# Layer 3 of the GNN kernel: log-softmax and output store reworked into five groups of node tiles inside the last aggregation

A Trainium2 kernel in raw Bass, reviewed for correctness before it was run.

## The reference

~~~python
import numpy as np
import jax
import jax.numpy as jnp
def _softmax(x, axis=-1):
    return jax.nn.softmax(x, axis=axis)
def _gelu(x):
    return jax.nn.gelu(x, approximate=True)
def _silu(x):
    return jax.nn.silu(x)
def _sigmoid(x):
    return jax.nn.sigmoid(x)
def _layernorm(x, axis=-1, eps=1e-05):
    m = jnp.mean(x, axis=axis, keepdims=True)
    v = jnp.var(x, axis=axis, keepdims=True)
    return (x - m) / jnp.sqrt(v + eps)
def _scatter_add(tgt, idx, src, axis=0):
    return tgt.at[idx].add(src)
def _segment_sum(src, seg, n):
    return jax.ops.segment_sum(src, seg, n)
kernel_name = 'mk_gnn_preln_d4_gnn_r32_41b06c'
def setup_inputs(seed: int=0):
    np.random.seed(seed)
    _w = jnp.asarray
    def _rec_inputs():
        import jax
        import jax.numpy as jnp
        _gk = jax.random.key(seed)
        x = -0.0001006 + 1 * jax.random.normal(jax.random.fold_in(_gk, 1), (3125, 96), jnp.float32)
        _s = jax.random.randint(jax.random.fold_in(_gk, 2), (50000,), 0, 3125, jnp.int32)
        _d = jax.random.randint(jax.random.fold_in(_gk, 3), (50000,), 0, 3125, jnp.int32)
        _loop = jnp.arange(3125, dtype=jnp.int32)
        src = jnp.concatenate([_s, _d, _loop])
        dst = jnp.concatenate([_d, _s, _loop])
        _o = jnp.argsort(dst, stable=True)
        src = src[_o]
        dst = dst[_o]
        edge_attr_64 = 0.000189758 + 1.00013 * jax.random.normal(jax.random.fold_in(_gk, 11), (103125, 64), jnp.float32)
        edge_weight = jax.random.uniform(jax.random.fold_in(_gk, 13), (103125,), jnp.float32, 0.0, 0.999998)
        return (x, src, dst, edge_attr_64, edge_weight)
    x, src, dst, edge_attr_64, edge_weight = _rec_inputs()
    def _L0_gnn_setup():
        import jax, jax.numpy as jnp
        import numpy as np
        K = 10
        ALPHA = 0.1
        BETA = 0.9
        N_NODES = 50000
        N_EDGES = 25000
        D_FEAT = 96
        key = jax.random.key(seed)
        k1, k2, k3 = jax.random.split(key, 3)
        x = jax.random.normal(k1, (N_NODES, D_FEAT), dtype=jnp.float32)
        row = jax.random.randint(k2, (N_EDGES,), 0, N_NODES, dtype=jnp.int64)
        col = jax.random.randint(k3, (N_EDGES,), 0, N_NODES, dtype=jnp.int64)
        edge_index = jnp.stack([row, col], axis=0)
        return {'x': x, 'edge_index': edge_index}
    _L0_gnn_all = _L0_gnn_setup()
    _L0_gnn_in = {k: v for k, v in _L0_gnn_all.items() if k in ()}
    del _L0_gnn_all
    def _L1_gnn_setup():
        import jax, jax.numpy as jnp
        import numpy as np
        N, E = (50000, 25000)
        NODE_DIM, EDGE_DIM = (96, 64)
        IN_DIM = 2 * NODE_DIM + EDGE_DIM
        key = jax.random.key(seed)
        k = jax.random.split(key, 7)
        h = jax.random.normal(k[0], (N, NODE_DIM), dtype=jnp.float32)
        edge_index = jax.random.randint(k[1], (2, E), 0, N, dtype=jnp.int64)
        edge_attr = jax.random.normal(k[2], (E, EDGE_DIM), dtype=jnp.float32)
        s = 1.0 / np.sqrt(IN_DIM)
        W_e = jax.random.uniform(k[3], (IN_DIM, NODE_DIM), jnp.float32, -s, s)
        b_e = jax.random.uniform(k[4], (NODE_DIM,), jnp.float32, -s, s)
        W_n = jax.random.uniform(k[5], (IN_DIM, NODE_DIM), jnp.float32, -s, s)
        b_n = jax.random.uniform(k[6], (NODE_DIM,), jnp.float32, -s, s)
        return {'h': h, 'edge_index': edge_index, 'edge_attr': edge_attr, 'W_e': W_e, 'b_e': b_e, 'W_n': W_n, 'b_n': b_n}
    _L1_gnn_all = _L1_gnn_setup()
    _L1_gnn_in = {k: v for k, v in _L1_gnn_all.items() if k in ('W_e', 'b_e', 'W_n', 'b_n')}
    del _L1_gnn_all
    def _L2_gnn_setup():
        import jax, jax.numpy as jnp
        import numpy as np
        EPS = 1e-05
        def _gcn_conv(x, edge_index, W, b):
            h = x @ W
            src, dst = (edge_index[0], edge_index[1])
            msgs = h[src]
            agg = jax.ops.segment_sum(msgs, dst, num_segments=x.shape[0])
            return agg + b
        def _graph_norm(x, weight, bias, mean_scale):
            mean = jnp.mean(x, axis=0, keepdims=True)
            xc = x - mean_scale * mean
            var = jnp.mean(xc * xc, axis=0, keepdims=True)
            return xc * jax.lax.rsqrt(var + EPS) * weight + bias
        key = jax.random.key(seed)
        ks = jax.random.split(key, 8)
        N, E, D = (50000, 25000, 96)
        x = jax.random.normal(ks[0], (N, D), dtype=jnp.float32)
        edge_index = jax.random.randint(ks[1], (2, E), 0, N, dtype=jnp.int32)
        s = 1.0 / np.sqrt(D)
        W1 = jax.random.normal(ks[2], (D, D), dtype=jnp.float32) * s
        b1 = jnp.zeros((D,), dtype=jnp.float32)
        W2 = jax.random.normal(ks[3], (D, D), dtype=jnp.float32) * s
        b2 = jnp.zeros((D,), dtype=jnp.float32)
        gn1_w = jnp.ones((D,), dtype=jnp.float32)
        gn1_b = jnp.zeros((D,), dtype=jnp.float32)
        gn1_a = jnp.ones((D,), dtype=jnp.float32)
        gn2_w = jnp.ones((D,), dtype=jnp.float32)
        gn2_b = jnp.zeros((D,), dtype=jnp.float32)
        gn2_a = jnp.ones((D,), dtype=jnp.float32)
        return {'x': x, 'edge_index': edge_index, 'W1': W1, 'b1': b1, 'W2': W2, 'b2': b2, 'gn1_w': gn1_w, 'gn1_b': gn1_b, 'gn1_a': gn1_a, 'gn2_w': gn2_w, 'gn2_b': gn2_b, 'gn2_a': gn2_a}
    _L2_gnn_all = _L2_gnn_setup()
    _L2_gnn_in = {k: v for k, v in _L2_gnn_all.items() if k in ('W1', 'b1', 'W2', 'b2', 'gn1_w', 'gn1_b', 'gn1_a', 'gn2_w', 'gn2_b', 'gn2_a')}
    del _L2_gnn_all
    def _L3_gnn_setup():
        import jax, jax.numpy as jnp
        import numpy as np
        N_NODES = 50000
        N_EDGES = 25000
        FEAT = 96
        def gcn_conv(x, edge_index, edge_weight, W, b, n_nodes):
            row, col = (edge_index[0], edge_index[1])
            loop = jnp.arange(n_nodes, dtype=edge_index.dtype)
            row = jnp.concatenate([row, loop])
            col = jnp.concatenate([col, loop])
            ew = jnp.concatenate([edge_weight, jnp.ones((n_nodes,), x.dtype)])
            deg = jax.ops.segment_sum(ew, col, num_segments=n_nodes)
            dinv = jnp.where(deg > 0, jax.lax.rsqrt(deg), jnp.zeros_like(deg))
            norm = dinv[row] * ew * dinv[col]
            h = x @ W
            msg = h[row] * norm[:, None]
            out = jax.ops.segment_sum(msg, col, num_segments=n_nodes)
            return out + b
        key = jax.random.key(seed)
        k = jax.random.split(key, 6)
        x = jax.random.normal(k[0], (N_NODES, FEAT), dtype=jnp.float32)
        edge_index = jax.random.randint(k[1], (2, N_EDGES), 0, N_NODES, dtype=jnp.int64)
        edge_weight = jax.random.uniform(k[2], (N_EDGES,), dtype=jnp.float32)
        s = 1.0 / np.sqrt(FEAT)
        W1 = jax.random.normal(k[3], (FEAT, FEAT), dtype=jnp.float32) * s
        W2 = jax.random.normal(k[4], (FEAT, FEAT), dtype=jnp.float32) * s
        b1 = jnp.zeros((FEAT,), dtype=jnp.float32)
        b2 = jnp.zeros((FEAT,), dtype=jnp.float32)
        return {'x': x, 'edge_index': edge_index, 'edge_weight': edge_weight, 'W1': W1, 'b1': b1, 'W2': W2, 'b2': b2}
    _L3_gnn_all = _L3_gnn_setup()
    _L3_gnn_in = {k: v for k, v in _L3_gnn_all.items() if k in ('W1', 'b1', 'W2', 'b2')}
    del _L3_gnn_all
    return {'x': x, 'src': src, 'dst': dst, 'edge_attr_64': edge_attr_64, 'edge_weight': edge_weight, 'L1_gnn_W_e': _L1_gnn_in['W_e'], 'L1_gnn_b_e': _L1_gnn_in['b_e'], 'L1_gnn_W_n': _L1_gnn_in['W_n'], 'L1_gnn_b_n': _L1_gnn_in['b_n'], 'L2_gnn_W1': _L2_gnn_in['W1'], 'L2_gnn_b1': _L2_gnn_in['b1'], 'L2_gnn_W2': _L2_gnn_in['W2'], 'L2_gnn_b2': _L2_gnn_in['b2'], 'L2_gnn_gn1_w': _L2_gnn_in['gn1_w'], 'L2_gnn_gn1_b': _L2_gnn_in['gn1_b'], 'L2_gnn_gn1_a': _L2_gnn_in['gn1_a'], 'L2_gnn_gn2_w': _L2_gnn_in['gn2_w'], 'L2_gnn_gn2_b': _L2_gnn_in['gn2_b'], 'L2_gnn_gn2_a': _L2_gnn_in['gn2_a'], 'L3_gnn_W1': _L3_gnn_in['W1'], 'L3_gnn_b1': _L3_gnn_in['b1'], 'L3_gnn_W2': _L3_gnn_in['W2'], 'L3_gnn_b2': _L3_gnn_in['b2']}
def reference(x, src, dst, edge_attr_64, edge_weight, L1_gnn_W_e, L1_gnn_b_e, L1_gnn_W_n, L1_gnn_b_n, L2_gnn_W1, L2_gnn_b1, L2_gnn_W2, L2_gnn_b2, L2_gnn_gn1_w, L2_gnn_gn1_b, L2_gnn_gn1_a, L2_gnn_gn2_w, L2_gnn_gn2_b, L2_gnn_gn2_a, L3_gnn_W1, L3_gnn_b1, L3_gnn_W2, L3_gnn_b2):
    import jax
    import jax.numpy as jnp
    def _L0_gnn_ref(x, edge_index):
        import jax, jax.numpy as jnp
        import numpy as np
        K = 10
        ALPHA = 0.1
        BETA = 0.9
        N_NODES = 50000
        N_EDGES = 25000
        D_FEAT = 96
        n = x.shape[0]
        row, col = (edge_index[0], edge_index[1])
        ones = jnp.ones((edge_index.shape[1],), dtype=x.dtype)
        deg_row = jnp.maximum(jax.ops.segment_sum(ones, row, num_segments=n), 1.0)
        deg_col = jnp.maximum(jax.ops.segment_sum(ones, col, num_segments=n), 1.0)
        w = jax.lax.rsqrt(deg_row[row] * deg_col[col])
        def spmm(feat):
            msg = feat[col] * w[:, None]
            return jax.ops.segment_sum(msg, row, num_segments=n)
        h = x
        out = h
        for _ in range(K):
            out = spmm(out) * BETA + h * ALPHA
        theta = BETA ** K + ALPHA * sum((BETA ** i for i in range(K)))
        return out / jnp.asarray(theta, dtype=x.dtype)
    def _L1_gnn_ref(h, edge_index, edge_attr, W_e, b_e, W_n, b_n):
        import jax, jax.numpy as jnp
        import numpy as np
        N, E = (50000, 25000)
        NODE_DIM, EDGE_DIM = (96, 64)
        IN_DIM = 2 * NODE_DIM + EDGE_DIM
        src, dst = (edge_index[0], edge_index[1])
        concat = jnp.concatenate([h[src], h[dst], edge_attr], axis=-1)
        gates = jax.nn.sigmoid(concat @ W_e + b_e)
        messages = jax.nn.softplus(concat @ W_n + b_n)
        gated = gates * messages
        n = h.shape[0]
        h_new = jax.ops.segment_sum(gated, dst, num_segments=n)
        edge_count = jax.ops.segment_sum(jnp.ones((dst.shape[0],), h.dtype), dst, num_segments=n)
        edge_count = jnp.clip(edge_count, 1.0, None)[:, None]
        return h + h_new / edge_count
    def _L2_gnn_ref(x, edge_index, W1, b1, W2, b2, gn1_w, gn1_b, gn1_a, gn2_w, gn2_b, gn2_a):
        import jax, jax.numpy as jnp
        import numpy as np
        EPS = 1e-05
        def _gcn_conv(x, edge_index, W, b):
            h = x @ W
            src, dst = (edge_index[0], edge_index[1])
            msgs = h[src]
            agg = jax.ops.segment_sum(msgs, dst, num_segments=x.shape[0])
            return agg + b
        def _graph_norm(x, weight, bias, mean_scale):
            mean = jnp.mean(x, axis=0, keepdims=True)
            xc = x - mean_scale * mean
            var = jnp.mean(xc * xc, axis=0, keepdims=True)
            return xc * jax.lax.rsqrt(var + EPS) * weight + bias
        identity = x
        h = _gcn_conv(x, edge_index, W1, b1)
        h = _graph_norm(h, gn1_w, gn1_b, gn1_a)
        h = jax.nn.relu(h)
        h = h + identity
        identity = h
        h2 = _gcn_conv(h, edge_index, W2, b2)
        h2 = _graph_norm(h2, gn2_w, gn2_b, gn2_a)
        h2 = jax.nn.relu(h2)
        h2 = h2 + identity
        return h2
    def _L3_gnn_ref(x, edge_index, edge_weight, W1, b1, W2, b2):
        import jax, jax.numpy as jnp
        import numpy as np
        N_NODES = 50000
        N_EDGES = 25000
        FEAT = 96
        def gcn_conv(x, edge_index, edge_weight, W, b, n_nodes):
            row, col = (edge_index[0], edge_index[1])
            loop = jnp.arange(n_nodes, dtype=edge_index.dtype)
            row = jnp.concatenate([row, loop])
            col = jnp.concatenate([col, loop])
            ew = jnp.concatenate([edge_weight, jnp.ones((n_nodes,), x.dtype)])
            deg = jax.ops.segment_sum(ew, col, num_segments=n_nodes)
            dinv = jnp.where(deg > 0, jax.lax.rsqrt(deg), jnp.zeros_like(deg))
            norm = dinv[row] * ew * dinv[col]
            h = x @ W
            msg = h[row] * norm[:, None]
            out = jax.ops.segment_sum(msg, col, num_segments=n_nodes)
            return out + b
        n = x.shape[0]
        h = gcn_conv(x, edge_index, edge_weight, W1, b1, n)
        h = jax.nn.relu(h)
        h = gcn_conv(h, edge_index, edge_weight, W2, b2, n)
        return jax.nn.log_softmax(h, axis=1)
    edge_index = jnp.stack([src, dst])
    h = jnp.maximum(_layernorm(x, axis=-1), 0.0)
    x = x + _L0_gnn_ref(h, edge_index)
    h = jnp.maximum(_layernorm(x, axis=-1), 0.0)
    x = x + _L1_gnn_ref(h, edge_index, edge_attr_64, L1_gnn_W_e, L1_gnn_b_e, L1_gnn_W_n, L1_gnn_b_n)
    h = jnp.maximum(_layernorm(x, axis=-1), 0.0)
    x = x + _L2_gnn_ref(h, edge_index, L2_gnn_W1, L2_gnn_b1, L2_gnn_W2, L2_gnn_b2, L2_gnn_gn1_w, L2_gnn_gn1_b, L2_gnn_gn1_a, L2_gnn_gn2_w, L2_gnn_gn2_b, L2_gnn_gn2_a)
    h = jnp.maximum(_layernorm(x, axis=-1), 0.0)
    x = x + _L3_gnn_ref(h, edge_index, edge_weight, L3_gnn_W1, L3_gnn_b1, L3_gnn_W2, L3_gnn_b2)
    return x
_drawn_inputs = setup_inputs
def setup_inputs(seed=0):
    import zlib
    import numpy as np
    out = dict(_drawn_inputs(seed))
    spreads = {'L2_gnn_b1': (0.0, 0.8),
     'L2_gnn_b2': (0.0, 0.8),
     'L2_gnn_gn1_w': (1.0, 0.2),
     'L2_gnn_gn1_b': (0.0, 0.33),
     'L2_gnn_gn1_a': (1.0, 0.2),
     'L2_gnn_gn2_w': (1.0, 0.2),
     'L2_gnn_gn2_b': (0.0, 0.339),
     'L2_gnn_gn2_a': (1.0, 0.2),
     'L3_gnn_b1': (0.0, 0.43),
     'L3_gnn_b2': (0.0, 0.271)}
    factors = {'edge_attr_64': 8.0, 'edge_weight': 8.0, 'L1_gnn_b_e': 8.0, 'L1_gnn_b_n': 8.0}
    for name, (base, spread) in spreads.items():
        noise = np.random.default_rng([zlib.crc32(name.encode()), seed]).standard_normal(out[name].shape)
        drawn = base * np.exp(spread * noise) if base else spread * noise
        out[name] = jnp.asarray(drawn.astype(out[name].dtype))
    for name, factor in factors.items():
        out[name] = (out[name] * factor).astype(out[name].dtype)
    return out
~~~

## The kernel before

This version passed the check below.

Parts that the change does not touch are left out, as marked.

~~~python
from contextlib import ExitStack
import concourse.bass as bass
from concourse import mybir
F32, F16, BF16 = mybir.dt.float32, mybir.dt.float16, mybir.dt.bfloat16
I32, I16 = mybir.dt.int32, mybir.dt.int16
ALU = mybir.AluOpType
ACT = mybir.ActivationFunctionType
AX = mybir.AxisListType
P = 128
N, D, E, DE = 3125, 96, 103125, 64
NT = -(-N // P)
NP = NT * P
LAST = N - (NT - 1) * P
ET = 896
EG = ET // P
WIN = 8
NW = NP // WIN
WPT = P // WIN
WC = WIN * NT
CH = 4
SE = 6
NO_NODE = 4000
QG = 5
TCLAMP = -(-E // P)
ETC = TCLAMP + 16
ETB = TCLAMP + CH
K_STEPS, ALPHA, BETA = 10, 0.1, 0.9
THETA = BETA ** K_STEPS + ALPHA * sum(BETA ** i for i in range(K_STEPS))
LN_EPS = 1e-5
USCALE = 64.0
RING = 5
EVAC0 = 7
TG = ((0, 7), (7, 13), (13, 19), (19, 25))
LOSCALE = 2048.0
class Scope:
    def __init__(self, nc, ctx, stage):
        self.nc, self.ctx, self.stage = nc, ctx, stage
    def sb(self, name, shape, dt):
        return self.ctx.enter_context(self.nc.sbuf_tensor(f"{self.stage}_{name}", shape, dt))
    def ps(self, name, shape, dt=F32):
        return self.ctx.enter_context(self.nc.psum_tensor(f"{self.stage}_{name}", shape, dt))
    def sem(self, name):
        return self.ctx.enter_context(self.nc.semaphore(f"{self.stage}_{name}"))
# ... lines 44 to 50 left out
def edge_ranges(nc, src_cols, dst_cols, dst_rows, w_cols, tab_d, row_d, key, smod, wpart):
    with ExitStack() as ctx:
# ... lines 53 to 125 left out
        def _(dve):
# ... lines 127 to 132 left out
            nc.vector.tensor_tensor(spread[:, 0, :, :], ident[:, :].unsqueeze(1).to_broadcast([P, EG, P]),
                                    least[:, :].unsqueeze(2).to_broadcast([P, EG, P]), ALU.mult).then_inc(s_diag, 1)
            do(nc.vector.tensor_reduce(most[:, :], rowsI[:, :, :], AX.X, ALU.max))
            nc.vector.tensor_tensor(spread[:, 1, :, :], ident[:, :].unsqueeze(1).to_broadcast([P, EG, P]),
                                    most[:, :].unsqueeze(2).to_broadcast([P, EG, P]), ALU.mult).then_inc(s_diag, 1)
            do(nc.vector.tensor_copy(rows16[:, :, :], rowsI[:, :, :]))
            dve.sem_inc(s_r16, 1)
# ... lines 140 to 162 left out
            do(nc.vector.tensor_copy(wpart[:, 0, :], weight[:, :]))
            do(nc.vector.tensor_tensor(left, weight[:, :], wpart[:, 0, :], ALU.subtract))
            do(nc.vector.tensor_copy(wpart[:, 1, :], left))
            do(nc.vector.tensor_tensor(left, left, wpart[:, 1, :], ALU.subtract))
            do(nc.vector.tensor_copy(wpart[:, 2, :], left))
def build_matrices(nc, tab_d, key, smod, wpart, CT, indeg, C_d, W_d):
    with ExitStack() as ctx:
# ... lines 170 to 176 left out
        M = m.sb("M", [P, 3, WC, CH], BF16)
        S = m.sb("S", [P, 3, 4, P, CH], BF16)
# ... lines 179 to 201 left out
        def window_range(eng, regs, b):
            why = "edge_ranges clamps the tables"
            return (nc.s_assert_within(eng.snap(regs[2 * b]), 0, TCLAMP, skip_runtime_bounds_check_because=why),
                    nc.s_assert_within(eng.snap(regs[2 * b + 1]), 1, TCLAMP + 1,
                                       skip_runtime_bounds_check_because=why))
# ... lines 207 to 230 left out
        def _(dve):
# ... lines 232 to 234 left out
            def operands(slot, w, t, keys, hots, made, n):
                nc.vector.tensor_scalar(kw[:, slot, :], key[:, bass.ds(t, CH)], wbase[:, bass.ds(w, 1)], 1000.0,
                                        ALU.subtract, ALU.min).then_inc(keys, 1)
                nc.vector.tensor_tensor(S[:, slot, 0, :, :], colsS[:, :, :],
                                        smod[:, bass.ds(t, CH)].unsqueeze(1).to_broadcast([P, P, CH]),
                                        ALU.is_equal).then_inc(hots, 1)
                dve.wait_ge(keys, n)
                nc.vector.tensor_tensor(M[:, slot, :, :], colsM[:, :, :],
                                        kw[:, slot, :].unsqueeze(1).to_broadcast([P, WC, CH]), ALU.is_equal)
                dve.wait_ge(hots, n)
                nc.vector.tensor_tensor(
                    S[:, slot, 1:4, :, :], S[:, slot, 0, :, :].unsqueeze(1).to_broadcast([P, 3, P, CH]),
                    wpart[:, :, bass.ds(t, CH)].unsqueeze(2).to_broadcast([P, 3, P, CH]),
                    ALU.mult).then_inc(made, 1)
            regs = [dve.alloc_register(f"dve_bound{r}") for r in range(8)]
# ... lines 250 to 266 left out
        def _(pe):
# ... lines 268 to 275 left out
            def products(slot, bank, tiles, first):
                for u in tiles:
                    for part in range(4):
                        out = win[:, bank, 0:WC] if part == 0 else win[:, bank, WC:2 * WC]
                        mm = pe.matmul(out, S[:, slot, part, :, u], M[:, slot, :, u],
                                       start=(first and u == 0 and part == 0),
                                       stop=(u == CH - 1 and part in (0, 3)), skip_group_check=True)
                return mm
            regs = [pe.alloc_register(f"pe_bound{r}") for r in range(8)]
            load_ranges(pe, regs, 0)
# ... lines 286 to 310 left out
        def _(act):
            act.preload_act_table(ACT.Copy)
            with act.Fori(0, NT) as j:
# ... lines 314 to 326 left out
                for g, (a, b) in enumerate(TG):
                    act.wait_ge(s_tp, j * len(TG) + g + 1)
                    nc.scalar.activation(CT[:, bass.ds(j, 1), a * P:b * P],
                                         tp[:, g, 0:b - a, :].rearrange("p k d -> p (k d)").unsqueeze(1), ACT.Copy,
                                         accum_out=indeg[:, bass.ds(j * len(TG) + g, 1)]).then_inc(s_ct, 1)
def layernorm_relu(nc, do, act_do, x, out, stat, scratch, eps=LN_EPS):
    mean, var, rstd = stat[:, 0, :], stat[:, 1, :], stat[:, 2, :]
    do(nc.vector.tensor_reduce(mean, x, AX.X, ALU.add))
    do(nc.vector.tensor_scalar(mean, mean, 1.0 / D, None, ALU.mult))
    do(nc.vector.tensor_tensor(out, x, mean.unsqueeze(2).to_broadcast([P, NT, D]), ALU.subtract))
    do(nc.vector.tensor_tensor(scratch, out, out, ALU.mult))
    do(nc.vector.tensor_reduce(var, scratch, AX.X, ALU.add))
    do(nc.vector.tensor_scalar(var, var, 1.0 / D, eps, ALU.mult, ALU.add))
    act_do()
    do(nc.vector.reciprocal(rstd, rstd))
    do(nc.vector.scalar_tensor_tensor(out, out, 0.0, rstd.unsqueeze(2).to_broadcast([P, NT, D]), ALU.max, ALU.mult))
def propagate(nc, x_in, CT, indeg, x_out_d):
    with ExitStack() as ctx:
# ... lines 345 to 348 left out
        U = m.sb("U", [P, 2, NT, 2, D], F16)
        one = m.sb("one", [P, 1], F16)
        stat = m.sb("stat", [P, 3, NT], F32)
        dc = m.sb("dc", [P, NT], F32)
        dr = m.sb("dr", [P, NT], F32)
# ... lines 354 to 371 left out
        s_d = m.sem("rests_made")
        s_fin = m.sem("x_updated")
        s_st = m.sem("x_stored")
        block = ctx.enter_context(nc.Block())
        @block.sync
        def _(sp):
            sp.dma_start(x[:, :, :], x_in.rearrange("(k p) f -> p k f", p=P)).then_inc(s_x, 16)
            sp.wait_ge(s_fin, NT)
            sp.dma_start(x_out_d.rearrange("(k p) f -> p k f", p=P), x[:, :, :]).then_inc(s_st, 16)
            sp.wait_ge(s_st, 16)
        @block.vector
        def _(dve):
            do = Chain(dve, s_v)
            def root(n):
                def wait():
                    dve.sem_inc(s_var, 1)
                    dve.wait_ge(s_root, n)
                return wait
            nc.vector.memset(one[:, :], 1.0).then_inc(s_one, 1)
            dve.wait_ge(s_x, 16)
            layernorm_relu(nc, do, root(1), x[:, :, :], h[:, :, :], stat, g[:, :, :])
            do(nc.vector.tensor_reduce(dc[:, :], indeg[:, :].rearrange("p (j g) -> p j g", g=len(TG)), AX.X, ALU.add))
            dve.wait_ge(s_deg, 1)
            do(nc.vector.tensor_scalar(dr[:, :], deg[:, 0:NT], 2.0, 1.0, ALU.mult, ALU.max))
            do(nc.vector.tensor_scalar(dc[:, :], dc[:, :], 2.0, 1.0, ALU.mult, ALU.max))
            root(3)()
            do(nc.vector.reciprocal(dc[:, :], dc[:, :]))
# ... lines 399 to 401 left out
            do(nc.vector.tensor_scalar(c[:, :], dr[:, :], 2.0 * BETA / USCALE / THETA, None, ALU.mult))
            do(nc.vector.tensor_tensor(g[:, :, :], h[:, :, :], gd[:, :].unsqueeze(2).to_broadcast([P, NT, D]), ALU.mult))
            do(nc.vector.scalar_tensor_tensor(x[:, :, :], h[:, :, :], ALPHA / THETA, x[:, :, :], ALU.mult, ALU.add))
            do(nc.vector.tensor_scalar(h[:, :, :], g[:, :, :], 1.0 / ALPHA, None, ALU.mult))
            do(nc.vector.tensor_copy(U[:, 0, :, 0, :], h[:, :, :]))
            do(nc.vector.tensor_tensor(h[:, :, :], h[:, :, :], U[:, 0, :, 0, :], ALU.subtract))
            do(nc.vector.tensor_scalar(U[:, 0, :, 1, :], h[:, :, :], LOSCALE, None, ALU.mult))
            dve.sem_inc(s_u, NT)
            def step(nxt, at, n):
                for k in range(NT):
# ... lines 412 to 414 left out
                    if nxt is None:
                        nc.vector.scalar_tensor_tensor(x[:, k, :], s[:, k % RING, :], c[:, k:k + 1], x[:, k, :],
                                                       ALU.mult, ALU.add).then_inc(s_fin, 1)
                        continue
                    nc.vector.scalar_tensor_tensor(v[:, k % RING, :], s[:, k % RING, :], a[:, k:k + 1], g[:, k, :],
                                                   ALU.mult, ALU.add).then_inc(s_new, 1)
                    dve.wait_ge(s_hi, n + k + 1)
                    nc.vector.tensor_tensor(d[:, k % RING, :], v[:, k % RING, :], U[:, nxt, k, 0, :], ALU.subtract).then_inc(s_d, 1)
            with dve.Fori(0, K_STEPS - 2, 2) as i:
                for b in range(2):
# ... lines 425 to 428 left out
        def _(act):
            act.wait_ge(s_var, 1)
            nc.scalar.sqrt(stat[:, 2, :], stat[:, 1, :]).then_inc(s_root, 1)
            act.wait_ge(s_var, 2)
            nc.scalar.sqrt(dc[:, :], dc[:, :]).then_inc(s_root, 1)
            nc.scalar.sqrt(dr[:, :], dr[:, :]).then_inc(s_root, 1)
            def step(nxt, n):
                for k in range(NT + 1):
                    if k < NT:
# ... lines 438 to 440 left out
                        if nxt is not None:
                            act.wait_ge(s_new, n + k + 1)
                            nc.scalar.activation(U[:, nxt, k, 0, :], v[:, k % RING, :], ACT.Copy).then_inc(s_hi, 1)
                    if k >= 1 and nxt is not None:
                        act.wait_ge(s_d, n + k)
                        nc.scalar.activation(U[:, nxt, k - 1, 1, :], d[:, (k - 1) % RING, :], ACT.Copy,
# ... lines 447 to 482 left out
def node_terms(nc, x_in, dst_cols, w_cols, We, be, Wn, bn, tab_d, P_d, x, Q3, start):
    D2 = 2 * D
    with ExitStack() as ctx:
        m = Scope(nc, ctx, "terms1")
        h = m.sb("h", [P, NT, D], F32)
        stat = m.sb("stat", [P, 3, NT], F32)
        rowno = m.sb("rowno", [P, P], F32)
        colno = m.sb("colno", [P, P], F32)
        ident = m.sb("ident", [P, P], F32)
        W = m.sb("W", [D, 2, D2], F32)
# ... lines 493 to 510 left out
        s_Q = m.sem("target_terms_out")
        s_st = m.sem("source_terms_stored")
        s_tab = m.sem("edge_tables_loaded")
        s_dst = m.sem("targets_loaded")
        block = ctx.enter_context(nc.Block())
        @block.sync
        def _(sp):
            sp.dma_start(x[:, :, :], x_in.rearrange("(k p) f -> p k f", p=P)).then_inc(s_x, 16)
            for i, (w, b) in enumerate(((We, be), (Wn, bn))):
                sp.dma_start(W[:, 0, i * D:(i + 1) * D], w[0:D, :]).then_inc(s_w, 16)
                sp.dma_start(W[:, 1, i * D:(i + 1) * D], w[D:2 * D, :]).then_inc(s_w, 16)
                sp.dma_start(bias[:, i * D:(i + 1) * D],
                             b.rearrange("(o f) -> o f", o=1).to_broadcast([P, D])).then_inc(s_w, 16)
            sp.dma_start(start.tab[:, :, :], tab_d[(QG - 1) * P:(QG - 1) * P + NT + 1, :].rearrange("(o q) b -> o q b", o=1)).then_inc(s_tab, 16)
            sp.dma_start(start.dstI[:, :], dst_cols).then_inc(s_dst, 16)
# ... lines 526 to 529 left out
            sp.wait_ge(s_P, NT)
            sp.dma_start(P_d.rearrange("(k p) f -> p k f", p=P), Pn[:, :, :]).then_inc(s_st, 16)
            sp.wait_ge(s_st, 16)
        @block.gpsimd
        def _(pool):
# ... lines 535 to 551 left out
        def _(dve):
# ... lines 553 to 558 left out
            dve.wait_ge(s_x, 16)
            layernorm_relu(nc, do, root, x[:, :, :], h[:, :, :], stat, Qf[:, :, 0:D])
            dve.sem_inc(s_h, 1)
            do(nc.vector.tensor_tensor(x[:, :, :], x[:, :, :], h[:, :, :], ALU.add))
            dve.wait_ge(s_w, 96)
            for k in range(NT):
                dve.wait_ge(s_P, k + 1)
                nc.vector.tensor_tensor(Qf[:, k, :], prod[:, k % 4, D2:2 * D2], bias[:, :], ALU.add).then_inc(s_Q, 1)
                if k % 5 == 4:
                    dve.wait_ge(s_Q, k + 1)
                    q = slice(k - 4, k + 1)
                    do(nc.vector.tensor_copy(Q3[:, q, 0, :], Qf[:, q, :]))
                    do(nc.vector.tensor_tensor(Qf[:, q, :], Qf[:, q, :], Q3[:, q, 0, :], ALU.subtract))
                    do(nc.vector.tensor_copy(Q3[:, q, 1, :], Qf[:, q, :]))
                    do(nc.vector.tensor_tensor(Qf[:, q, :], Qf[:, q, :], Q3[:, q, 1, :], ALU.subtract))
                    do(nc.vector.tensor_copy(Q3[:, q, 2, :], Qf[:, q, :]))
        @block.scalar
        def _(act):
            act.wait_ge(s_var, 1)
            nc.scalar.sqrt(stat[:, 2, :], stat[:, 1, :]).then_inc(s_root, 1)
            for k in range(NT + 1):
                if k < NT:
# ... lines 581 to 601 left out
def gated_edges(nc, x_in, src_cols, dst_cols, w_cols, attr, We, be, Wn, bn, tab_d, row_d, P_d, x, wdeg):
    D2 = 2 * D
    with ExitStack() as ctx:
# ... lines 605 to 618 left out
        R = m.sb("R", [P, 2, SE, D2], F32)
# ... lines 620 to 623 left out
        G = m.sb("G", [P, 2, SE, D + 2], F32)
# ... lines 625 to 639 left out
        s_abs = m.sem("magnitudes_made")
        s_e = m.sem("exponentials_made")
        s_l = m.sem("logarithms_made")
        s_ms = m.sem("gate_log_and_message_made")
# ... lines 644 to 649 left out
        def first_range(eng):
            regs = [eng.alloc_register(f"layer1_bound{r}_{eng.engine.name}") for r in range(2)]
            eng.load(regs, tab[0:1, 0:1, :])
            return regs
        def ranges(eng, regs, j):
            why = "edge_ranges clamps the tables"
            t0 = nc.s_assert_within(eng.snap(regs[0]), 0, TCLAMP, skip_runtime_bounds_check_because=why)
            end = nc.s_assert_within(eng.snap(regs[1]), 1, TCLAMP + 1, skip_runtime_bounds_check_because=why)
            eng.load(regs, tab[0:1, bass.ds(j + 1, 1), :])
            return t0, end
        @block.sync
        def _(sp):
# ... lines 662 to 664 left out
            with sp.Fori(0, NT) as j:
                t0, end = ranges(sp, bounds, j)
                with sp.Fori(t0, end, 2 * SE) as t:
                    p = sp.snap(n)
                    for h in range(2):
                        first = t + h * SE
                        sp.wait_ge(s_hT, p + h + 1)
                        sp.sem_inc(s_taken, 1)
                        sp.dma_start(rows[:, h, :], row_d[:, bass.ds(first * P, SE * P)].to_broadcast([P, SE * P])).then_inc(s_rows[h], 16)
                        sp.wait_ge(s_att, p + h + 1)
                        sp.sem_inc(s_taken, 1)
# ... lines 676 to 704 left out
        def _(dve):
# ... lines 706 to 718 left out
            def onehots(h, t, j):
                nc.vector.tensor_copy(G[:, h, :, D:D + 1], ew[:, bass.ds(t + h * SE, SE)].unsqueeze(2))
                nc.vector.tensor_tensor(hot[:, h, :, :],
                                        nodes[:, bass.ds(j * P, P)].unsqueeze(1).to_broadcast([P, SE, P]),
                                        dstF[:, bass.ds(t + h * SE, SE)].unsqueeze(2).to_broadcast([P, SE, P]),
                                        ALU.is_equal).then_inc(s_hot, 1)
            def add(h, p, arrived):
# ... lines 726 to 733 left out
            def logs(h, p):
                dve.wait_ge(s_l, p + 2)
                nc.vector.scalar_tensor_tensor(z[:, h, :, D:], z[:, h, :, D:], 0.0, y[:, h, :, D:],
                                               ALU.max, ALU.add)
                nc.vector.scalar_tensor_tensor(z[:, h, :, 0:D], z[:, h, :, 0:D], 0.0, y[:, h, :, 0:D],
                                               ALU.min, ALU.subtract).then_inc(s_ms, 1)
            def gated(h, p):
                dve.wait_ge(s_g, p + 3)
                nc.vector.tensor_tensor(G[:, h, :, 0:D], y[:, h, :, 0:D], z[:, h, :, D:],
                                        ALU.mult).then_inc(s_G, 1)
            def accumulate(h, p, j):
                dve.wait_ge(s_seg, p + 3)
                into = agg[:, bass.ds(j, 1), :]
                nc.vector.tensor_tensor(into, into, acc[h][:, 0:D + 2].unsqueeze(1), ALU.add).then_inc(s_acc, 1)
            bounds = first_range(dve)
            with dve.Fori(0, NT) as j:
# ... lines 750 to 779 left out
            do(nc.vector.tensor_copy(wdeg[:, :], agg[:, :, D]))
            do(nc.vector.tensor_scalar(cnt, agg[:, :, D + 1], 1.0, None, ALU.max))
            do(nc.vector.reciprocal(cnt, cnt))
            do(nc.vector.tensor_tensor(agg[:, :, 0:D], agg[:, :, 0:D], cnt.unsqueeze(2).to_broadcast([P, NT, D]), ALU.mult))
            do(nc.vector.tensor_tensor(x[:, :, :], x[:, :, :], agg[:, :, 0:D], ALU.add))
        @block.scalar
        def _(act):
# ... lines 787 to 791 left out
            def gates(h, p):
                act.wait_ge(s_ms, p + 2)
                nc.scalar.activation(y[:, h, :, 0:D], z[:, h, :, 0:D], ACT.Exp).then_inc(s_g, 1)
            def magnitude(h, p):
                act.wait_ge(s_add, p + 3)
                nc.scalar.activation(y[:, h, :, :], z[:, h, :, :], ACT.Abs).then_inc(s_abs, 1)
            def softplus(h, p):
                act.wait_ge(s_abs, p + 1)
                nc.scalar.activation(y[:, h, :, :], y[:, h, :, :], ACT.Exp, scale=-1.0).then_inc(s_e, 1)
                act.wait_ge(s_e, p + 1)
                nc.scalar.activation(y[:, h, :, :], y[:, h, :, :], ACT.Ln, bias=1.0).then_inc(s_l, 1)
            bounds = first_range(act)
            with act.Fori(0, NT) as j:
# ... lines 805 to 860 left out
def residual_gcn(nc, x, C_d, layers):
    with ExitStack() as ctx:
        m = Scope(nc, ctx, "layer2")
        C = m.sb("C", [P, NT, NT, P], F16)
        h = m.sb("h", [P, NT, D], F32)
        cv = m.sb("cv", [P, NT, D], F32)
        U = m.sb("U", [P, NT, 3, D], BF16)
        ident = m.sb("ident", [P, P], F32)
        mask = m.sb("mask", [P, 2, P], F32)
        W = m.sb("W", [D, 2, D], F32)
        vec = m.sb("vec", [P, 2, 4, D], F32)
        stat = m.sb("stat", [P, 3, NT], F32)
        hT = m.sb("hT", [D, 2, P], F32)
        rest = m.sb("rest", [P, 2, D], F32)
# ... lines 875 to 879 left out
        acc = m.ps("acc", [P, 4, 512])
        tot = tp[:, 2:4, :]
        s_par = m.sem("parameters_loaded")
        s_C = [m.sem(f"C_loaded{q}") for q in range(5)]
# ... lines 884 to 905 left out
        NL = len(layers)
        @block.sync
        def _(sp):
            for i, (w, b, gw, gb, ga) in enumerate(layers):
                sp.dma_start(W[:, i, :], w).then_inc(s_par, 16)
                for q, vct in enumerate((b, gw, gb, ga)):
                    sp.dma_start(vec[:, i, q, :], vct.rearrange("(o f) -> o f", o=1).to_broadcast([P, D])).then_inc(s_par, 16)
            for j in range(NT):
                sp.dma_start(C[:, j, :, :].rearrange("p k d -> p (k d)"), C_d[j, :, :]).then_inc(s_C[j // 5], 16)
# ... lines 915 to 921 left out
        def _(dve):
            do = Chain(dve, s_v)
            def root(n):
                def wait():
                    dve.sem_inc(s_var, 1)
                    dve.wait_ge(s_root, n)
                return wait
            dve.wait_ge(s_c, 2)
            do(nc.vector.tensor_tensor(ident[:, :], mask[:, 0, :], mask[:, 1, :], ALU.is_equal))
            do(nc.vector.memset(mask[:, 0, :], 1.0))
            nc.vector.tensor_scalar(mask[:, 1, :], mask[:, 1, :], float(LAST), None, ALU.is_lt).then_inc(s_id, 1)
            layernorm_relu(nc, do, root(1), x[:, :, :], h[:, :, :], stat, cv[:, :, :])
            dve.wait_ge(s_par, 16 * 5 * NL)
            for i in range(NL):
                base = i * NT
                dve.sem_inc(s_h, 1)
                for k in range(NT + 1):
                    if k < NT:
# ... lines 940 to 942 left out
                        nc.vector.tensor_tensor(rest[:, k % 2, :], tp[:, k % 4, P:P + D], U[:, k, 0, :],
                                                ALU.subtract).then_inc(s_r, 1)
                    if k >= 1:
                        dve.wait_ge(s_u1, base + k)
                        nc.vector.tensor_tensor(U[:, k - 1, 2, :], rest[:, (k - 1) % 2, :], U[:, k - 1, 1, :],
                                                ALU.subtract).then_inc(s_u2, 1)
                for j in range(NT):
                    dve.wait_ge(s_p2, base + j + 1)
# ... lines 951 to 955 left out
                dve.wait_ge(s_sum, i + 1)
                do(nc.vector.scalar_tensor_tensor(mu[:, :], tot[:, 0, 0:D], 1.0 / N, vec[:, i, 3, :], ALU.mult, ALU.mult))
                do(nc.vector.tensor_tensor(cv[:, :, :], cv[:, :, :], mu[:, :].unsqueeze(1).to_broadcast([P, NT, D]), ALU.subtract))
                dve.sem_inc(s_xc, 1)
                dve.wait_ge(s_sqs, (i + 1) * 5)
                do(nc.vector.tensor_scalar(mu[:, :], tot[:, 1, 0:D], 1.0 / N, LN_EPS, ALU.mult, ALU.add))
                root(2 + i)()
                do(nc.vector.reciprocal(sd[:, :], sd[:, :]))
                do(nc.vector.tensor_tensor(sd[:, :], sd[:, :], vec[:, i, 1, :], ALU.mult))
                do(nc.vector.tensor_tensor(cv[:, :, :], cv[:, :, :], sd[:, :].unsqueeze(1).to_broadcast([P, NT, D]), ALU.mult))
                do(nc.vector.tensor_tensor(cv[:, :, :], cv[:, :, :], vec[:, i, 2, :].unsqueeze(1).to_broadcast([P, NT, D]), ALU.add))
                do(nc.vector.scalar_tensor_tensor(h[:, :, :], cv[:, :, :], 0.0, h[:, :, :], ALU.max, ALU.add))
            do(nc.vector.tensor_tensor(x[:, :, :], x[:, :, :], h[:, :, :], ALU.add))
        @block.scalar
        def _(act):
            act.wait_ge(s_var, 1)
            nc.scalar.sqrt(stat[:, 2, :], stat[:, 1, :]).then_inc(s_root, 1)
            for i in range(NL):
                base = i * NT
# ... lines 975 to 996 left out
        def _(pe):
            pe.wait_ge(s_id, 1)
            pe.wait_ge(s_par, 16 * 5 * NL)
            for i in range(NL):
# ... lines 1001 to 1011 left out
                for j in range(NT + 2):
                    if j < NT:
                        if base + j >= 4:
                            pe.wait_ge(s_cv, base + j - 3)
                        if i == 0 and j % 5 == 0:
                            pe.wait_ge(s_C[j // 5], 5 * 16)
                        for k in range(NT):
# ... lines 1019 to 1022 left out
                                           start=(k == 0), stop=(k == NT - 1))
                        mm.then_inc(s_acc, 1)
                    if j >= 2:
                        t = j - 2
                        pe.wait_ge(s_cv, base + t + 1)
                        mm = pe.matmul(tot[:, 0, 0:D], mask[:, int(t == NT - 1), :], cv[:, t, :],
                                       start=(t == 0), stop=(t == NT - 1))
                mm.then_inc(s_sum, 1)
                for q in range(5):
                    pe.wait_ge(s_sq, i * 5 + q + 1)
                    for u in range(5):
                        t = 5 * q + u
                        mm = pe.matmul(tot[:, 1, 0:D], mask[:, int(t == NT - 1), :], sq[:, t, :],
                                       start=(t == 0), stop=(t == NT - 1))
                    mm.then_inc(s_sqs, 1)
def stream_plan(orders, slots):
    holder, last, uses, loads = [None] * slots, [None] * slots, [], []
    for u, j in enumerate(j for order in orders for j in order):
        hit = j in holder
        if not hit:
            s = holder.index(None) if None in holder else min(range(slots), key=lambda q: last[q])
            loads.append((j, s, last[s]))
            holder[s] = j
        s = holder.index(j)
        last[s] = u
        uses.append((j, s, not hit))
    return uses, loads
def weighted_gcn(nc, x, W_d, wdeg, layers, out):
    RW = 12
    orders = (list(range(NT)), list(range(NT))[::-1])
    uses, loads = stream_plan(orders, RW)
    with ExitStack() as ctx:
        m = Scope(nc, ctx, "layer3")
        ring = m.sb("ring", [P, RW, NT, P], F32)
        h = m.sb("h", [P, NT, D], F32)
        V = m.sb("V", [P, NT, D], F32)
        ident = m.sb("ident", [P, P], F32)
        colno = m.sb("colno", [P, P], F32)
        W = m.sb("W", [D, 2, D], F32)
        bias = m.sb("bias", [P, 2, D], F32)
        stat = m.sb("stat", [P, 3, NT], F32)
        dinv = m.sb("dinv", [P, NT], F32)
        pos = m.sb("pos", [P, NT], F32)
        hT = m.sb("hT", [D, 2, P], F32)
        part = m.sb("part", [P, 2, D], F32)
        tp = m.ps("tp", [P, 4, 512])
        acc = m.ps("acc", [P, 4, 512])
        s_par = m.sem("parameters_loaded")
        s_W = [m.sem(f"W_slot{s}_loaded") for s in range(RW)]
        s_c = m.sem("iotas_made")
        s_v = m.sem("dve_chain")
        s_var = m.sem("root_wanted")
        s_root = m.sem("root_made")
        s_h = m.sem("h_made")
        s_tp = m.sem("h_turned")
        s_hT = m.sem("turned_h_out")
        s_pr = m.sem("hV_done")
        s_V = m.sem("scaled_made")
        s_acc = m.sem("aggregates_done")
        s_o = m.sem("conv_tiles_made")
        s_exp = m.sem("exponentials_wanted")
        s_e = m.sem("exponentials_made")
        s_st = m.sem("out_stored")
        s_fin = m.sem("out_made")
        block = ctx.enter_context(nc.Block())
        NL = len(layers)
        @block.sync
        def _(sp):
            for i, (w, b) in enumerate(layers):
                sp.dma_start(W[:, i, :], w).then_inc(s_par, 16)
                sp.dma_start(bias[:, i, :], b.rearrange("(o f) -> o f", o=1).to_broadcast([P, D])).then_inc(s_par, 16)
            for j, s, freed in loads:
                if freed is not None:
                    sp.wait_ge(s_acc, freed + 1)
                sp.dma_start(ring[:, s, :, :].rearrange("p k d -> p (k d)"), W_d[j, :, :]).then_inc(s_W[s], 16)
            sp.wait_ge(s_fin, 1)
            sp.dma_start(out.rearrange("(k p) f -> p k f", p=P), x[:, :, :]).then_inc(s_st, 16)
            sp.wait_ge(s_st, 16)
        @block.gpsimd
        def _(pool):
            nc.gpsimd.iota(colno[:, :], pattern=[[1, P]], base=0, channel_multiplier=0,
                           allow_small_or_imprecise_dtypes=True).then_inc(s_c, 1)
            nc.gpsimd.iota(ident[:, :], pattern=[[0, P]], base=0, channel_multiplier=1,
                           allow_small_or_imprecise_dtypes=True).then_inc(s_c, 1)
        @block.vector
        def _(dve):
            do = Chain(dve, s_v)
            def root(n):
                def wait():
                    dve.sem_inc(s_var, 1)
                    dve.wait_ge(s_root, n)
                return wait
            dve.wait_ge(s_c, 2)
            do(nc.vector.tensor_tensor(ident[:, :], ident[:, :], colno[:, :], ALU.is_equal))
            do(nc.vector.tensor_scalar(dinv[:, :], wdeg[:, :], 1.0, None, ALU.add))
            do(nc.vector.tensor_scalar(pos[:, :], dinv[:, :], 0.0, None, ALU.is_gt))
            do(nc.vector.tensor_scalar(dinv[:, :], dinv[:, :], 1e-30, None, ALU.max))
            root(1)()
            do(nc.vector.reciprocal(dinv[:, :], dinv[:, :]))
            do(nc.vector.tensor_tensor(dinv[:, :], dinv[:, :], pos[:, :], ALU.mult))
            layernorm_relu(nc, do, root(2), x[:, :, :], h[:, :, :], stat, V[:, :, :])
            dve.wait_ge(s_par, 16 * 2 * NL)
            for i in range(NL):
                base = i * NT
                dve.sem_inc(s_h, 1)
                for k in range(NT):
                    dve.wait_ge(s_pr, base + k + 1)
                    nc.vector.tensor_scalar(V[:, k, :], tp[:, k % 4, P:P + D], dinv[:, k:k + 1], None,
                                            ALU.mult).then_inc(s_V, 1)
                for n, j in enumerate(orders[i]):
                    dve.wait_ge(s_acc, base + n + 1)
                    if n == 0:
                        dve.wait_ge(s_V, base + NT)
                    do(nc.vector.tensor_tensor(part[:, n % 2, :], acc[:, n % 4, 0:D], V[:, j, :], ALU.add))
                    nc.vector.scalar_tensor_tensor(h[:, j, :], part[:, n % 2, :], dinv[:, j:j + 1], bias[:, i, :],
                                                   ALU.mult, ALU.add).then_inc(s_o, 1)
                dve.wait_ge(s_o, base + NT)
                if i == 0:
                    do(nc.vector.tensor_scalar(h[:, :, :], h[:, :, :], 0.0, None, ALU.max))
            top, tot = stat[:, 0, :], stat[:, 1, :]
            do(nc.vector.tensor_reduce(top, h[:, :, :], AX.X, ALU.max))
            do(nc.vector.tensor_tensor(h[:, :, :], h[:, :, :], top.unsqueeze(2).to_broadcast([P, NT, D]), ALU.subtract))
            dve.sem_inc(s_exp, 1)
            do(nc.vector.tensor_tensor(x[:, :, :], x[:, :, :], h[:, :, :], ALU.add))
            dve.wait_ge(s_e, 1)
            do(nc.vector.tensor_reduce(tot, V[:, :, :], AX.X, ALU.add))
            dve.sem_inc(s_exp, 1)
            dve.wait_ge(s_e, 2)
            nc.vector.tensor_tensor(x[:, :, :], x[:, :, :], stat[:, 2, :].unsqueeze(2).to_broadcast([P, NT, D]),
                                    ALU.subtract).then_inc(s_fin, 1)
        @block.scalar
        def _(act):
            act.wait_ge(s_var, 1)
            nc.scalar.sqrt(dinv[:, :], dinv[:, :]).then_inc(s_root, 1)
            act.wait_ge(s_var, 2)
            nc.scalar.sqrt(stat[:, 2, :], stat[:, 1, :]).then_inc(s_root, 1)
            for i in range(NL):
                for k in range(NT):
                    act.wait_ge(s_tp, i * NT + k + 1)
                    nc.scalar.activation(hT[:, k % 2, :], tp[0:D, k % 4, 0:P], ACT.Copy).then_inc(s_hT, 1)
            act.wait_ge(s_exp, 1)
            nc.scalar.activation(V[:, :, :], h[:, :, :], ACT.Exp).then_inc(s_e, 1)
            act.wait_ge(s_exp, 2)
            nc.scalar.activation(stat[:, 2, :], stat[:, 1, :], ACT.Ln).then_inc(s_e, 1)
        @block.tensor
        def _(pe):
            pe.wait_ge(s_par, 16 * 2 * NL)
            seen = {}
            for i in range(NL):
                base = i * NT
                pe.wait_ge(s_h, i + 1)
                for k in range(NT + 1):
                    if k < NT:
                        if k >= 4:
                            pe.wait_ge(s_V, base + k - 3)
                        pe.transpose(tp[0:D, k % 4, 0:P], h[:, k, :], ident[:, :]).then_inc(s_tp, 1)
                    if k >= 1:
                        pe.wait_ge(s_hT, base + k)
                        pe.matmul(tp[:, (k - 1) % 4, P:P + D], hT[:, (k - 1) % 2, :], W[:, i, :],
                                  start=True, stop=True).then_inc(s_pr, 1)
                for n in range(NT):
                    j, s, load = uses[base + n]
                    if base + n >= 4:
                        pe.wait_ge(s_o, base + n - 3)
                    if load:
                        seen[s] = seen.get(s, 0) + 16
                        pe.wait_ge(s_W[s], seen[s])
                    for k in range(NT):
                        if n == 0:
                            pe.wait_ge(s_V, base + k + 1)
                        mm = pe.matmul(acc[:, n % 4, 0:D], ring[:, s, k, :], V[:, k, :],
                                       start=(k == 0), stop=(k == NT - 1))
                    mm.then_inc(s_acc, 1)
def gnn(nc, x, src_cols, dst_cols, dst_rows, attr, w_cols, We, be, Wn, bn, W1, b1, W2, b2,
        g1w, g1b, g1a, g2w, g2b, g2a, V1, c1, V2, c2, out):
    tab_d = nc.dram_tensor("range_table", [QG * P, 2], I16, kind="Internal").ap()
    C_d = nc.dram_tensor("C_blocks", [NT, P, NP], F16, kind="Internal").ap()
    W_d = nc.dram_tensor("W_blocks", [NT, P, NP], F32, kind="Internal").ap()
    row_d = nc.dram_tensor("target_rows", [1, ET * P], I16, kind="Internal").ap()
    P_d = nc.dram_tensor("source_terms", [NP, 2 * D], F32, kind="Internal").ap()
    x1_d = nc.dram_tensor("x_after_layer0", [NP, D], F32, kind="Internal").ap()
    with ExitStack() as outer:
        o = Scope(nc, outer, "all6")
        indeg = o.sb("indeg", [P, NT * len(TG)], F32)
        CT = o.sb("CT", [P, NT, NP], F16)
        with ExitStack() as ctx:
            m = Scope(nc, ctx, "all7")
            key = m.sb("key", [P, ETB], F32)
            smod = m.sb("smod", [P, ETB], F16)
# ... lines 1212 to 1222 left out
def kernel(x, src, dst, edge_attr_64, edge_weight, L1_gnn_W_e, L1_gnn_b_e, L1_gnn_W_n, L1_gnn_b_n,
# ... lines 1224 to 1228 left out
    def padded(a, n, value=0):
        a = np.asarray(a)
        out = np.full((n,) + a.shape[1:], value, a.dtype)
        out[:len(a)] = a
        return out
    def columns(a):
        return np.ascontiguousarray(a.reshape(ET, P)[:ETC].T)
    dst_p = padded(dst, ET * P, NO_NODE)
    arrays = {
# ... lines 1238 to 1251 left out
    for name, a in arrays.items():
        a = arrays[name] = np.ascontiguousarray(a)
        args[name] = nc.dram_tensor(f"in_{name}", a.shape, mybir.dt.from_np(a.dtype), kind="ExternalInput").ap()
    out = nc.dram_tensor("out", (NP, D), F32, kind="ExternalOutput").ap()
    gnn(nc, out=out, **args)
    r = run_bass_kernel_spmd(nc, [{f"in_{name}": a for name, a in arrays.items()}], core_ids=[0])
    return r.results[0]["out"][:N]
~~~

## The change

The final log-softmax and the store of the result used to start only when all 25 aggregated tiles of the second convolution were ready. This version handles them in five groups of five tiles, in the reverse order in which the second convolution yields tiles, so that vector, scalar and DMA work overlaps the matmuls still running. A small buffer `ex` takes the exponentials in place of `V`, which the matmuls are still reading. One activation table set that holds both exp and log is loaded before the group loop, so the alternation of the two functions needs no table switches.

~~~diff
--- before.py
+++ after.py
@@ -1064,8 +1064,9 @@
         dinv = m.sb("dinv", [P, NT], F32)
         pos = m.sb("pos", [P, NT], F32)
         hT = m.sb("hT", [D, 2, P], F32)
         part = m.sb("part", [P, 2, D], F32)
+        ex = m.sb("ex", [P, 5, D], F32)
         tp = m.ps("tp", [P, 4, 512])
         acc = m.ps("acc", [P, 4, 512])
         s_par = m.sem("parameters_loaded")
         s_W = [m.sem(f"W_slot{s}_loaded") for s in range(RW)]
@@ -1085,8 +1086,11 @@
         s_st = m.sem("out_stored")
         s_fin = m.sem("out_made")
         block = ctx.enter_context(nc.Block())
         NL = len(layers)
+        GROUPS = NT // 5
+        def group(g):
+            return slice(NT - 5 * (g + 1), NT - 5 * g)
         @block.sync
         def _(sp):
             for i, (w, b) in enumerate(layers):
                 sp.dma_start(W[:, i, :], w).then_inc(s_par, 16)
@@ -1094,11 +1098,13 @@
             for j, s, freed in loads:
                 if freed is not None:
                     sp.wait_ge(s_acc, freed + 1)
                 sp.dma_start(ring[:, s, :, :].rearrange("p k d -> p (k d)"), W_d[j, :, :]).then_inc(s_W[s], 16)
-            sp.wait_ge(s_fin, 1)
-            sp.dma_start(out.rearrange("(k p) f -> p k f", p=P), x[:, :, :]).then_inc(s_st, 16)
-            sp.wait_ge(s_st, 16)
+            for g in range(GROUPS):
+                sp.wait_ge(s_fin, g + 1)
+                sp.dma_start(out.rearrange("(k p) f -> p k f", p=P)[:, group(g), :],
+                             x[:, group(g), :]).then_inc(s_st, 16)
+            sp.wait_ge(s_st, 16 * GROUPS)
         @block.gpsimd
         def _(pool):
             nc.gpsimd.iota(colno[:, :], pattern=[[1, P]], base=0, channel_multiplier=0,
                            allow_small_or_imprecise_dtypes=True).then_inc(s_c, 1)
@@ -1111,8 +1117,21 @@
                 def wait():
                     dve.sem_inc(s_var, 1)
                     dve.wait_ge(s_root, n)
                 return wait
+            def log_softmax(g):
+                t = group(g)
+                top, tot = stat[:, 0, t], stat[:, 1, t]
+                do(nc.vector.tensor_reduce(top, h[:, t, :], AX.X, ALU.max))
+                do(nc.vector.tensor_tensor(h[:, t, :], h[:, t, :], top.unsqueeze(2).to_broadcast([P, 5, D]), ALU.subtract))
+                dve.sem_inc(s_exp, 1)
+                do(nc.vector.tensor_tensor(x[:, t, :], x[:, t, :], h[:, t, :], ALU.add))
+                dve.wait_ge(s_e, 2 * g + 1)
+                do(nc.vector.tensor_reduce(tot, ex[:, :, :], AX.X, ALU.add))
+                dve.sem_inc(s_exp, 1)
+                dve.wait_ge(s_e, 2 * g + 2)
+                nc.vector.tensor_tensor(x[:, t, :], x[:, t, :], stat[:, 2, t].unsqueeze(2).to_broadcast([P, 5, D]),
+                                        ALU.subtract).then_inc(s_fin, 1)
             dve.wait_ge(s_c, 2)
             do(nc.vector.tensor_tensor(ident[:, :], ident[:, :], colno[:, :], ALU.is_equal))
             do(nc.vector.tensor_scalar(dinv[:, :], wdeg[:, :], 1.0, None, ALU.add))
             do(nc.vector.tensor_scalar(pos[:, :], dinv[:, :], 0.0, None, ALU.is_gt))
@@ -1135,22 +1154,14 @@
                         dve.wait_ge(s_V, base + NT)
                     do(nc.vector.tensor_tensor(part[:, n % 2, :], acc[:, n % 4, 0:D], V[:, j, :], ALU.add))
                     nc.vector.scalar_tensor_tensor(h[:, j, :], part[:, n % 2, :], dinv[:, j:j + 1], bias[:, i, :],
                                                    ALU.mult, ALU.add).then_inc(s_o, 1)
-                dve.wait_ge(s_o, base + NT)
+                    if i == 1 and n % 5 == 4:
+                        dve.wait_ge(s_o, base + n + 1)
+                        log_softmax(n // 5)
                 if i == 0:
+                    dve.wait_ge(s_o, NT)
                     do(nc.vector.tensor_scalar(h[:, :, :], h[:, :, :], 0.0, None, ALU.max))
-            top, tot = stat[:, 0, :], stat[:, 1, :]
-            do(nc.vector.tensor_reduce(top, h[:, :, :], AX.X, ALU.max))
-            do(nc.vector.tensor_tensor(h[:, :, :], h[:, :, :], top.unsqueeze(2).to_broadcast([P, NT, D]), ALU.subtract))
-            dve.sem_inc(s_exp, 1)
-            do(nc.vector.tensor_tensor(x[:, :, :], x[:, :, :], h[:, :, :], ALU.add))
-            dve.wait_ge(s_e, 1)
-            do(nc.vector.tensor_reduce(tot, V[:, :, :], AX.X, ALU.add))
-            dve.sem_inc(s_exp, 1)
-            dve.wait_ge(s_e, 2)
-            nc.vector.tensor_tensor(x[:, :, :], x[:, :, :], stat[:, 2, :].unsqueeze(2).to_broadcast([P, NT, D]),
-                                    ALU.subtract).then_inc(s_fin, 1)
         @block.scalar
         def _(act):
             act.wait_ge(s_var, 1)
             nc.scalar.sqrt(dinv[:, :], dinv[:, :]).then_inc(s_root, 1)
@@ -1159,12 +1170,14 @@
             for i in range(NL):
                 for k in range(NT):
                     act.wait_ge(s_tp, i * NT + k + 1)
                     nc.scalar.activation(hT[:, k % 2, :], tp[0:D, k % 4, 0:P], ACT.Copy).then_inc(s_hT, 1)
-            act.wait_ge(s_exp, 1)
-            nc.scalar.activation(V[:, :, :], h[:, :, :], ACT.Exp).then_inc(s_e, 1)
-            act.wait_ge(s_exp, 2)
-            nc.scalar.activation(stat[:, 2, :], stat[:, 1, :], ACT.Ln).then_inc(s_e, 1)
+            act.preload_act_table_set("natural_log_exp_and_others")
+            for g in range(GROUPS):
+                act.wait_ge(s_exp, 2 * g + 1)
+                nc.scalar.activation(ex[:, :, :], h[:, group(g), :], ACT.Exp).then_inc(s_e, 1)
+                act.wait_ge(s_exp, 2 * g + 2)
+                nc.scalar.activation(stat[:, 2, group(g)], stat[:, 1, group(g)], ACT.Ln).then_inc(s_e, 1)
         @block.tensor
         def _(pe):
             pe.wait_ge(s_par, 16 * 2 * NL)
             seen = {}
~~~

## The check

The check is the build for the chip, then a run in the instruction-level simulator with its race detector on. The run must end, and the outputs must be finite and agree with the reference within bounds. The ways it can end:

A. it passes
B. a data race: two accesses to the same memory (SBUF, PSUM or DRAM) that nothing orders, a PSUM bank conflict among them
C. a semaphore race: a wait that different increments can meet, or an increment or clear that is not ordered with a wait and can change what the wait sees
D. deadlock or hang: instructions wait on each other for ever, whether the build finds the cycle, the simulator stops, or the run times out
E. NaN or inf turns up in an output or on the way
F. wrong values: finite, but they differ from the reference by more than the check allows
G. a read of memory that was never written or still holds another tile's data, or an access out of bounds
H. the build refuses the kernel: no space, an operand or instruction that the hardware rules do not allow, or a check of the builder such as low-precision accumulation
I. the chip stops the program with an error

## The review, before the run

**Group indices.** `orders[1]` runs j = 24..0. At n = 4, 9, 14, 19, 24 the finished tiles are 20–24, 15–19, 10–14, 5–9 and 0–4. `group(g)` gives `slice(20, 25)` for g = 0 and `slice(0, 5)` for g = 4, so it matches. The five slices cover all 25 tiles once.

**h.** `dve.wait_ge(s_o, base + n + 1)` means s_o ≥ 30, 35, 40, 45, 50, which DVE's own increments have reached by then. It closes the write of `h[:, j, :]` before `tensor_reduce` reads it. PE's transposes of `h` for this layer finished earlier: DVE waited for every `s_pr`, and each of those matmuls follows its transpose. ACT reads only `h[:, group(g), :]`, while DVE later writes only other tiles.

**V.** PE and DVE still read `V` for later tiles while the exponentials run. Writing them there would now race; the new `ex` avoids it.

**ex, one buffer for five groups.** ACT writes it after s_exp ≥ 2g+1. DVE reads it after `dve.wait_ge(s_e, 2 * g + 1)`. That reduce is chained by `do`, and s_exp reaches 2g+2 and later 2g+3 only afterwards. The next Exp is therefore ordered behind the read.

**stat.** Rows 0, 1 and 2 are sliced per group. Ln reads row 1 after s_exp ≥ 2g+2, and the final subtract reads row 2 after s_e ≥ 2g+2. The layernorm's use of `stat` ended before the layer loop.

**Counts.** s_exp: two DVE increments per group, 10 in all; ACT waits for 1..10 in order. s_e: two ACT increments per group, 10 in all; DVE waits for 1..10. The strict alternation means no wait can be met by a different increment. s_fin: five increments from DVE, and SP waits for 1..5. s_st: five DMAs of 16, and the only wait is for 80, the full total, so sharing one semaphore is sound.

**x and out.** The subtract on `x[:, t, :]` carries the s_fin increment itself, so the store starts after it completes. No later instruction touches that group of `x`. The DRAM destinations are disjoint runs of 640 rows. The subtract is not chained, but the DVE instructions after it touch `part`, `acc`, `V`, `h` and other groups.

**Deadlock.** SP issues every ring load before its first s_fin wait. The last load frees use 37 and needs s_acc ≥ 38, so PE must have passed n = 12 of layer 1, for which it needs s_o ≥ 34. DVE reaches that after `log_softmax(0)`, which waits only for ACT. ACT has finished its 50 `hT` copies by then, because all transposes of the layer precede PE's aggregation. No cycle.

**PSUM.** `acc` still rotates over four banks under s_acc and s_o; the new code touches no PSUM.

**Layer 0 of the loop.** `dve.wait_ge(s_o, NT)` equals the old wait for base = 0.

**Space.** `ex` adds 1,920 bytes per partition. The layer-3 tensors then come to about 179.6 KB, of which `ring` is 153,600. The visible layer-2 tensors, beside the same `x`, already exceed 201 KB and build, so this fits.

**Shapes and numerics.** Reduce [P,5,96] to [P,5], broadcast back, Exp over [P,5,96], Ln over [P,5]: all consistent. The arithmetic is unchanged; the row maximum is still subtracted, so each sum is about 1 or more and Ln is finite. Slicing a rearranged AP has a precedent in slicing the AP `tot = tp[:, 2:4, :]`.

**Least trusted:** `act.preload_act_table_set("natural_log_exp_and_others")`. Only `preload_act_table(ACT.Copy)` is visible elsewhere. The Trainium skill's page on ScalarE activation LUTs lists that set as holding both exp and ln, so the name is right; whether the builder accepts the call cannot be read from the shown lines. The gated-edge layer also mixes Exp and Ln and may already use it.

Chances: A 88%, B 3%, C 2%, D 1%, E 0.5%, F 1%, G 0.5%, H 3.5%, I 0.5%.

Forecast: A.

## The result

The version passed the check.

## Which parts matter

Each of these was run through the same check:

- the change without its part at lines 1098 to 1100 (from `sp.wait_ge(s_fin, 1)`) of the kernel before: failed with a data race ("RaceCondition: Single-core race (core 0) / READ(all8_x) without proper synchronization with prior op WRITE(all8_x) which is DVE instruction #4087, but this READ is only synchronized with DVE instructions through #4080. The current op is SDMA packets on HWDGE queue of SP (qSPDynamicHW) engines 0,1,2,3,4,5,6,7,8,9,10,11,12,13,14,15 (#593 on engine 0). / Prior Instruction I-10136 : DVE TensorTensor wait:S[layer3_exponentials_made]>=4 out=[dt.float32@all8_x_set+1440:[[2400, 128], [1, 480]]] in=[dt.float32@all8_x_set+1440:[[2400, 128], [1, 480]], dt.float32@l")
- the change without its part at lines 1139 to 1152 (from `dve.wait_ge(s_o, base + NT)`) of the kernel before: deadlocked ("DeadlockException: Deadlock detected! / simulate(): machine quiescent with 13 timeline(s) still parked — deadlock: /   core 0 I-10303: parked on SemWait { wait: SyncWait { sync_type: semaphore, id: 232, ant_name: Some("layer3_exponentials_wanted"), wait_mode: sem_ge_imm, wait_value: Some(3), wait_reg: None }, receive_overhead_ns: 8 }")
- the change without its part at lines 1163 to 1166 (from `act.wait_ge(s_exp, 1)`) of the kernel before: failed with a data race ("RaceCondition: Single-core race (core 0) / WRITE(layer3_V) without proper synchronization with prior op READ(layer3_V) which is PE instruction #20707, but this WRITE is only synchronized with PE instructions through #20706. / Prior Instruction I-11406 :  PE Matmult wait:S[layer3_conv_tiles_made]>=27 out=[dt.float32@layer3_acc_set+512:[[2048, 128], [1, 96]]] in=[dt.float32@layer3_V_set:[[2400, 128], [1, 96]], dt.float32@layer3_ring_set+22400:[[38400, 128], [1, 128]]] start_tensor_calc=True stop_tensor_calc=False tile_size=(128, 128) tile_position=(0, 0) ")

## Why

The change holds because three parts changed together and their counts agree. The runs with a part left out test each one.

**Exponentials go to `ex`, not to `V`.** The first `log_softmax` runs after n = 4 of the second convolution, while PE may still have up to twenty tiles to aggregate from `V`. At that point DVE has passed `dve.wait_ge(s_acc, base + n + 1)`, which covers PE only through n = 4.

The run that kept the old scalar part, with its whole-`V` Exp behind `act.wait_ge(s_exp, 1)`, failed exactly there. The unordered read is a matmul with `wait:S[layer3_conv_tiles_made]>=27`. Since `pe.wait_ge(s_o, base + n - 3)` gives 25 + n - 3 = 27, this is n = 5. Its output at `layer3_acc_set+512` is bank 5 % 4 = 1, and its `V` operand has no offset, so it is the k = 0 matmul, the first after n = 4.

**Five stores, each behind its own `s_fin` value.** `sp.wait_ge(s_fin, g + 1)` precedes a store of `x[:, group(g), :]` only. With the old whole-`x` store behind `sp.wait_ge(s_fin, 1)`, the detector named a DVE write at `all8_x_set+1440` with a wait of 4 on `s_e`. 1440 / 96 = 15, the first tile of `group(1)`, and 4 = 2 * 1 + 2, so this is the final subtract of group 1.

The report says the read is ordered only through DVE instruction #4080, seven before #4087. Counting engine instructions back gives the reduce, add, subtract and reduce of `log_softmax(1)`, then the two instructions of n = 9, then the last one of n = 8. That fits SP's last ring load: it waits for use 37 (n = 12), and PE needed s_o ≥ 34, the increment of n = 8. The fit assumes that waits and `sem_inc` are not numbered.

**Matching semaphore counts.** DVE increments `s_exp` twice per group, and ACT waits for 2g+1 and 2g+2. With the old DVE tail kept, the code raises `s_exp` only to 2, while ACT in its second trip waits for 3. The deadlock report shows that wait parked with `wait_value: Some(3)`. By the code, ACT is the waiter, and the holder, DVE's program, comes to its end with no further increment to give. SP would likewise wait for `s_fin` ≥ 2 when only one increment exists.

**One `ex` for all groups.** The sum over `ex` is chained by `do`, and the next Exp waits for `s_exp` 2g+3, which DVE raises only in the following group. A second Exp released before that sum would overwrite live values; such a version was not run.

**Group order.** `orders[1]` is descending, so n = 4, 9, 14, 19, 24 completes tiles 20–24 down to 0–4, which is what `group(g)` returns. An ascending `group` would have read tiles of `h` whose second-convolution values were not yet made (not run). `dve.wait_ge(s_o, base + n + 1)` closes the last of the five writes before the row maximum.

**Numerics.** Each row still subtracts its own maximum and sums its own 96 values, so grouping changes no formula. The passing comparison supports this.

**Not settled.** No run drops `act.preload_act_table_set("natural_log_exp_and_others")` alone; the third run removed it together with the group loop. So the evidence does not show whether the call is needed for correctness or only saves table switches. `Chain` is among the lines left out, and the separate `dve.sem_inc(s_exp, 1)` relies on it having waited for the instruction before.

## On a chip

The pass does not show that the chip's active table holds both functions through the Exp/Ln alternation: the Trainium skill's page "ScalarE: Activation LUTs" says a function missing from the active set raises no fault and gives a wrong, smooth-looking result, though a compiler pass normally inserts the needed load. The same page allows table error far above fp32 rounding for exp. No chip run is shown.

## The review in hindsight

The forecast was right. The deciding steps were the group-to-tile map, the `s_exp`, `s_e` and `s_fin` counts, and the remark on `V`: "Writing them there would now race; the new `ex` avoids it." The third run shows that very race, with PE's n = 5 matmul. The deadlock paragraph's figures, use 37 and s_o ≥ 34, also fit the point through which the first run's store was ordered.

One argument was weak. "Slicing a rearranged AP has a precedent in slicing the AP `tot = tp[:, 2:4, :]`" shows that an AP can be sliced again, as in `tot[:, 0, 0:D]`, but `tot` is not a rearranged AP, so the precedent covers only part of the claim. The build accepting `out.rearrange("(k p) f -> p k f", p=P)[:, group(g), :]` settled that point; the cited line did not.

The preload call was rightly named as unreadable from the shown lines. The build took it.

## What to carry to other kernels

When a final phase is split into groups and moved inside a loop, list every buffer it used as scratch and ask which engine still reads it at the new, earlier point; here `V` was free before and no longer was. Give each group's store its own semaphore value: a store of the whole tensor behind the first group's increment is a race on the later groups. Recount increments and waits on all engines together, since one side left at the old count can park the other for ever, as in the second run, or let it go too early, as in the first.
